# A change to a kernel

A Trainium2 kernel in raw Bass. Each change is traced through the code before it is run; then its result is given, and at the end why.

## The inputs

The reference program's inputs, by name, type and shape:

~~~text
x: float32 [8, 128, 256]
ctx_2048: float32 [8, 128, 256]
mask_SxS2_bc0: bool [128, 128]
mask_BxS2_bk0: bool [8, 128]
g_xattn: float32 [1]
g_ffn: float32 [1]
L0_xattn_Wq: float32 [256, 256]
L0_xattn_bq: float32 [256]
L0_xattn_Wk: float32 [64, 256]
L0_xattn_bk: float32 [64]
L0_xattn_Wv: float32 [64, 256]
L0_xattn_bv: float32 [64]
L0_xattn_Wo: float32 [256, 256]
L0_xattn_bo: float32 [256]
L0_ffn_router_w: float32 [256, 16]
L0_ffn_gate_w: float32 [16, 256, 96]
L0_ffn_up_w: float32 [16, 256, 96]
L0_ffn_down_w: float32 [16, 96, 256]
~~~

## The kernel

This version passes the check below. Parts that the changes do not touch are left out, as marked.

~~~python
import numpy as np
from contextlib import ExitStack
import concourse.bass as bass
from concourse import mybir
P = 128
NB = 8
L = 128
NT = NB * L
D = 256
DC = D // P
HD = 8
G = 8
R = 4
GH = G // 2
QR = GH * HD
NQ = 2
TH = NT // NQ
TPH = NB // NQ
E = 16
F = 96
EPS = 1e-5
BIG = float(2 ** 100)
SCALE = 1.0 / float(np.sqrt(np.float32(HD)))
VW = 32
KR = 3 * QR + 2 * G
SQ_BANK = (0, 1, 5)
KZ = 3
LEAD = 12
RAMP = (8, 9, 11, 13, 15, 17, 19)
CH = NB * G
FT = E * F // P
UL = 3
WR = 4
CR = 3
GUC = 2 * DC * P
C_ID, C_G, C_IOTA, C_EPS, C_MH, C_E, C_N = 0, 128, 144, 160, 168, 176, 180
# ... lines 37 to 41 left out
ALU = mybir.AluOpType
ACT = mybir.ActivationFunctionType
X = mybir.AxisListType.X
def group_of(i):
    return 2 * (i % 4) + i // 4
# ... lines 47 to 59 left out
def expert_rows():
    e = np.arange(2 * E)[:, None] % E
    return (np.arange(FT * P)[None, :] // F == e).astype(np.bool_)
def build(nc, x, ctx_in, m_qk, m_pad, g_x, g_f, Wq, bq, Wk, bk, Wv, bv, Wo, bo, Rw, Gw, Uw, Dw, consts, pick, out):
    es = ExitStack()
    with es:
        def sb(name, shape, dt=F32):
            return es.enter_context(nc.sbuf_tensor(name, shape, dt))
        def sem(name):
            return es.enter_context(nc.semaphore(name))
        cst = sb("cst", [P, C_N])
        ident = cst[:, C_ID:C_ID + P]
# ... lines 72 to 79 left out
        NQW, NKW = DC * D, DC * P
# ... lines 81 to 85 left out
        rw = [sb(f"rw{i}", [P, DC, P], F32R) for i in range(2)]
        xT = [sb(f"xT{i}", [P, DC, NT], F32R) for i in range(2)]
        cT = [sb(f"cT{i}", [P, DC, NT], F32R) for i in range(2)]
        NBC = 2 * R + 5
        bperm = sb("bperm", [NBC, P])
        bias = sb("bias", [P, 16])
        q4 = sb("q4", [P, 2, R, NT], F32R)
        k4 = sb("k4", [P, 2, NT], F32R)
        kz = sb("kz", [P, KZ, G, L], F32R)
        vT = sb("vT", [P, NT])
        vz = sb("vz", [P, NB, G, VW])
        mqk_u = sb("mqk_u", [P, L], U8)
        pad_u = sb("pad_u", [P, NB * L], U8)
        mqk = sb("mqk", [P, L])
        padf = sb("padf", [P, NB * L])
        cmask = sb("cmask", [P, NB, L], BF16)
        qc_lo = sb("qc_lo", [P, DC, TH], F32R)
        qc_hi = [xn[:, 0:TPH].bitcast(F32R).rearrange("p b d -> p (b d)").rearrange("p (c n) -> p c n", c=DC),
                 cT[0][:].rearrange("p c n -> p (c n)")[:, 0:DC * TH].rearrange("p (c n) -> p c n", c=DC)]
        bo_b = sb("bo_b", [P, D])
        gate = sb("gate", [P, 2])
        tg = sb("tg", [P, 2])
        stats = sb("stats", [P, NB, 6])
        mv = sb("mv", [P, NB, 2])
        vare = sb("vare", [P, NB])
        rstd = sb("rstd", [P, NB])
        nmr = sb("nmr", [P, NB])
        mneg = sb("mneg", [P, R, G])
        mt = sb("mt", [P, R, KR], F32R)
        pT = sb("pT", [P, 2, G // 2, R * L])
        o_sb = sb("o_sb", [P, R * L])
        rden = sb("rden", [P, R, G])
        an = sb("an", [P, G, R, HD])
        aT = [sb(f"aT{i}", [P, DC, L], F32R) for i in range(2)]
        s16 = vT
        sn = sb("sn", [P, NB, E])
        top = sb("top", [P, NB, 8])
        topi = sb("topi", [P, NB, 8], U32)
        topf = sb("topf", [P, NB, 8])
        dif = sb("dif", [P, NB])
        e2 = sb("e2", [P, NB])
        den2 = sb("den2", [P, NB])
        inv2 = sb("inv2", [P, NB])
        w1 = sb("w1", [P, NB])
# ... lines 130 to 133 left out
        p_flat = pT[:].rearrange("p h j n -> p (h j n)")
        q_flat = q4[:].rearrange("p h r n -> p (h r n)")
        act_g = p_flat[:, 0:2 * TH].rearrange("p (s n) -> p s n", s=2)
        h_su = p_flat[:, 2 * TH:(2 + UL) * TH].rearrange("p (s n) -> p s n", s=UL)
        h_all = p_flat[:, (2 + UL) * TH:(3 + UL) * TH]
        hh = q_flat[:, 0:2 * TH].rearrange("p (s n) -> p s n", s=2)
        hl = q_flat[:, 2 * TH:4 * TH].rearrange("p (s n) -> p s n", s=2)
        comb_t = sb("comb_t", [E, NT])
        c_rep = w_t[:, 0:CR * TH].bitcast(F32).rearrange("p (s n) -> p s n", s=CR)
        zero = sb("zero", [P, 1])
        def gu_view(t, flat):
            return t[:].rearrange(flat)[:, 0:WR * GUC].rearrange("p (s m c f) -> p s m c f", s=WR, m=2, c=DC)
# ... lines 146 to 149 left out
        comb_d = nc.dram_tensor("comb_d", (E, NT), F32).ap()
        bank = [es.enter_context(nc.psum_tensor(f"bank{i}", [P, 512], F32)) for i in range(8)]
# ... lines 152 to 156 left out
        d_out = sem("d_out")
        pool_init = sem("pool_init")
        pool_step = sem("pool_step")
        mask_ok = sem("mask_ok")
        xb_ok = sem("xb_ok")
        kz_ok = sem("kz_ok")
        d_rep = [sem(f"d_rep{i}") for i in range(CR)]
        rep_used = sem("rep_used")
        d_comb = [sem(f"d_comb{h}") for h in range(NQ)]
        var_ok = sem("var_ok")
        rstd_ok = sem("rstd_ok")
        xn_ok = sem("xn_ok")
        brow_ok = sem("brow_ok")
        d_qn = [sem(f"d_qn{r}") for r in range(R)]
        d_qc = [sem(f"d_qc{h}") for h in range(NQ)]
        d_kd = sem("d_kd")
        near_hi = sem("near_hi")
        far_hi = sem("far_hi")
        k_near = sem("k_near")
        q_near = sem("q_near")
        job_done = sem("job_done")
        job_hi = sem("job_hi")
        job_lo = sem("job_lo")
        q_lo = sem("q_lo")
        k_ok = sem("k_ok")
        v_ok = sem("v_ok")
        mt_ok = sem("mt_ok")
        s_done = sem("s_done")
        max_ok = sem("max_ok")
        m_parts = sem("m_parts")
        st_done = sem("st_done")
        p_done = sem("p_done")
# ... lines 189 to 204 left out
        PHASE_A = [("wkv",), ("c", 0, 0), ("c", 0, 1), ("wq",), ("x", 0, 0), ("x", 0, 1), ("bias",), ("kv", 0),
                   ("q", 0, 0), ("q", 0, 1), ("MT", 0)]
        AT_SLOT = {("vn", 0): 0, ("c", 1, 0): 0, ("c", 1, 1): 1, ("kv", 1): 3, ("x", 1, 0): 7, ("x", 1, 1): 8,
                   ("q", 1, 0): 9, ("q", 1, 1): 10, ("wo",): 12, ("vn", 1): 16}
        NORM_SLOT = {}
# ... lines 210 to 218 left out
        ROUTE = {"SC": (48, 73), "SN": (49, 75), "best": (51, 76), "weights": (53, 77), "CT": (55, 79)}
# ... lines 220 to 222 left out
        ORDER = [(t, h) for h in range(NQ) for t in range(WR)] + [(t, h) for t in range(WR, FT) for h in range(NQ)]
        LASTN = {t: max(n for n, (u, _) in enumerate(ORDER) if u == t) for t in range(FT)}
        UP_SLOT = {0: 64, 1: 66, 2: 70, 3: 74, 4: 77, 5: 80, 6: 81}
        WEIGH_SLOT = {0: 66, 1: 70, 2: 74, 3: 77, 4: 83}
        DOWN_SLOT = {0: 68, 1: 72, 2: 76, 3: 78}
        SLOTS = 84
        LATER = sorted(AT_SLOT, key=lambda j: AT_SLOT[j])
        JOBS = PHASE_A + LATER
        NA = len(PHASE_A)
# ... lines 232 to 237 left out
        ln = {j: n for n, j in enumerate(j for j in JOBS if j[0] not in ("MT", "q", "kv"))}
        def emptied(j):
            if j[0] == "MT":
                return mt_ok, j[1] + 1
            if j[0] == "q":
                return q_lo, DC * j[1] + j[2] + 1
            if j[0] == "kv":
                return k_ok, 2 * (j[1] + 1)
            return job_lo, ln[j] + 1
        A_BANK = (2, 3, 4, 5, 6, 7, 2, 4, 3, 6, 7, 7)
        BANK = {j: A_BANK[n] if n < NA else 6 + n % 2 for n, j in enumerate(JOBS)}
        def jbank(j):
            return bank[BANK[j]]
        def before(j):
            same = [k for k in JOBS[:jn[j]] if BANK[k] == BANK[j]]
            return same[-1] if same else None
        def issued(s):
            if s < 0:
                return G
            return RAMP[s] if s < len(RAMP) else min(CH, LEAD + s + 1)
        def ahead(s):
            return range(issued(s - 1), issued(s))
        def jobs_at(s):
            return [j for j in LATER if AT_SLOT.get(j) == s]
        def takes_at(s):
            return jobs_at(s - 1)
        def toks(t):
            return slice(t * L, (t + 1) * L)
        def half(h):
            return slice(h * TH, (h + 1) * TH)
        NEAR, FAR = slice(0, L), slice(L, TH)
        def pieces(t):
            out_, at = [], P * t
            while at < P * (t + 1):
                e = at // F
                n = min((e + 1) * F, P * (t + 1)) - at
                out_.append((e, at - e * F, at - e * F + n, at - P * t))
                at += n
            return out_
        block = es.enter_context(nc.Block())
        @block.sync
        def _(sp):
            sp.dma_start(x_sb[:, 0:2, :], x[0:2].rearrange("b p d -> p b d")).then_inc(d_x0, 16)
            sp.dma_start(x_sb[:, 2:TPH, :], x[2:TPH].rearrange("b p d -> p b d")).then_inc(d_x, 16)
            sp.dma_start(c_sb[:, 0:TPH, :], ctx_in[0:TPH].rearrange("b p d -> p b d")).then_inc(d_ctx, 16)
            sp.dma_start(wq_n[:], Wq.rearrange("(o p) d -> p o d", p=P)).then_inc(d_wq, 16)
# ... lines 284 to 291 left out
            sp.dma_start(bperm[2 * R + 2:2 * R + 3, :].rearrange("a (u n) -> a u n", u=2),
                         bv.rearrange("(a n) -> a n", a=1).unsqueeze(1).to_broadcast([1, 2, 64])).then_inc(d_b, 16)
            sp.dma_start(gate[:, 0:1], g_x.rearrange("(a n) -> a n", a=1).to_broadcast([P, 1])).then_inc(d_gate, 16)
            sp.dma_start(gate[:, 1:2], g_f.rearrange("(a n) -> a n", a=1).to_broadcast([P, 1])).then_inc(d_gate, 16)
            sp.dma_start(bo_b[:], bo.rearrange("(a n) -> a n", a=1).to_broadcast([P, D])).then_inc(d_bo, 16)
            sp.dma_start(pad_u[:], m_pad.rearrange("(a b) k -> a (b k)", a=1).to_broadcast([P, NB * L])).then_inc(d_mask, 16)
            sp.dma_start(mqk_u[:], m_qk).then_inc(d_mask, 16)
            def copy_near(r):
                sp.wait_ge(near_hi, 2 + 2 * (r + 1))
                sp.dma_start(q4[2 * QR:3 * QR, :, r, NEAR].bitcast(F32), q4[0:QR, :, r, NEAR].bitcast(F32)).then_inc(d_qn[r], 16)
            def spread_queries(h):
                at = FAR if h == 0 else slice(0, TH)
                to = slice(h * TH + at.start, h * TH + at.stop)
                if h == 0:
                    sp.wait_ge(far_hi, 2 + DC)
                else:
                    sp.wait_ge(job_hi, hn["q", 1, DC - 1] + 1)
                for k, qc in ((0, qc_hi[h]), (2, qc_hi[h]), (1, qc_lo[:])):
                    if k == 1:
                        sp.wait_ge(*emptied(("q", h, DC - 1)))
                    for i in range(4):
                        sp.dma_start(q4[k * QR:(k + 1) * QR, i % 2, i // 2::2, to].bitcast(F32),
                                     qc[i * QR:(i + 1) * QR, :, at].bitcast(F32)).then_inc(d_qc[h], 16)
            sp.wait_ge(d_x, 16)
            sp.dma_start(x_sb[:, TPH:NB, :], x[TPH:NB].rearrange("b p d -> p b d")).then_inc(d_x, 16)
            sp.wait_ge(d_ctx, 16)
            sp.dma_start(c_sb[:, TPH:NB, :], ctx_in[TPH:NB].rearrange("b p d -> p b d")).then_inc(d_ctx, 16)
            sp.dma_start(wo_n[:], Wo.rearrange("(o p) d -> p o d", p=P)).then_inc(d_wo, 16)
            sp.dma_start(rw_n[:], Rw.rearrange("(c p) e -> p c e", p=P)).then_inc(d_rw, 16)
            for r in range(R):
                copy_near(r)
            sp.wait_ge(far_hi, 2)
            sp.dma_start(k4[QR:2 * QR, :, FAR].bitcast(F32), k4[0:QR, :, FAR].bitcast(F32)).then_inc(d_kd, 16)
            spread_queries(0)
            sp.wait_ge(job_hi, hn["kv", 1] + 2)
            sp.dma_start(k4[QR:2 * QR, :, TH:NT].bitcast(F32), k4[0:QR, :, TH:NT].bitcast(F32)).then_inc(d_kd, 16)
            spread_queries(1)
            sp.wait_ge(job_done, jn["c", 1, 1] + 1)
            sp.wait_ge(mask_ok, 2)
            def load_tile(t):
                if t >= WR:
                    sp.wait_ge(wd_ok, t - WR + 1)
                s = t % WR
                for m, W in enumerate((Gw, Uw)):
                    for e, f0, f1, at in pieces(t):
                        sp.dma_start(raw_gu[:, s, m, :, at:at + f1 - f0],
                                     W[e, :, f0:f1].rearrange("(c p) f -> p c f", p=P)).then_inc(d_raw[s], 16)
                sp.dma_start(raw_d[:, s], Dw.rearrange("e f d -> (e f) d")[t * P:(t + 1) * P]).then_inc(d_raw[s], 16)
            def repeat_weights(n):
                t, h = ORDER[n]
                if t == 0:
                    sp.wait_ge(*emptied(("CT", h)))
                    sp.dma_start(comb_d[:, half(h)], comb_t[:, half(h)]).then_inc(d_comb[h], 16)
                    sp.wait_ge(d_comb[h], 16)
                if n >= CR:
                    sp.wait_ge(rep_used, n - CR + 1)
                for e, f0, f1, at in pieces(t):
                    sp.dma_start(c_rep[at:at + f1 - f0, n % CR],
                                 comb_d[e:e + 1, half(h)].to_broadcast([f1 - f0, TH])).then_inc(d_rep[n % CR], 16)
            for t in range(2 * WR):
                load_tile(t)
# ... lines 353 to 367 left out
        def _(pool):
            n_own = [0]
            def step(ins):
                n_own[0] += 1
                ins.then_inc(pool_step, 1)
                pool.wait_ge(pool_step, n_own[0])
            def inverse_deviation(k, t0, n):
                pool.wait_ge(var_ok, k + 1)
                step(pool.tensor_tensor(vare[:, t0:t0 + n], mv[:, t0:t0 + n, 1], cst[:, C_EPS:C_EPS + n], ALU.add))
                power = pool.tensor_tensor(rstd[:, t0:t0 + n], vare[:, t0:t0 + n], cst[:, C_MH:C_MH + n], ALU.pow)
                if k:
                    step(power)
                    step(pool.tensor_tensor(nmr[:, t0:t0 + n], mv[:, t0:t0 + n, 0], rstd[:, t0:t0 + n], ALU.mult))
                    pool.tensor_scalar(nmr[:, t0:t0 + n], nmr[:, t0:t0 + n], -1.0, None, ALU.mult).then_inc(rstd_ok, 1)
                else:
                    power.then_inc(rstd_ok, 1)
            pool.memset(k4[:].bitcast(F32), 1.0)
            pool.memset(zero[:], 0.0).then_inc(pool_init, 1)
            pool.memset(vz[:], 0.0).then_inc(pool_init, 1)
            pool.wait_ge(d_cst, 16)
            inverse_deviation(0, 0, TPH)
            pool.wait_ge(pool_init, 2)
            for sub in range(2):
                pool.memset(vz[:, :, sub::2, 16 * sub + HD:16 * sub + HD + 1], 1.0)
            pool.memset(mt[:].bitcast(F32), 0.0)
            pool.tensor_copy(ident_b[:], ident).then_inc(pool_init, 1)
            def separate_keys(b):
                if b >= KZ:
                    pool.wait_ge(st_done, G * (b - KZ + 1))
                s = b % KZ
                for hf in range(2):
                    if b < 2:
                        pool.wait_ge(k_near if b == 0 else k_ok, hf + 1)
                    if b in (1, TPH):
                        pool.wait_ge(d_kd, 16 * (1 + b // TPH))
                    g = slice(GH * hf, GH * (hf + 1))
                    ins = pool.tensor_tensor(
                        kz[0:KR, s, g],
                        k4[0:KR, hf, toks(b)].bitcast(F32).unsqueeze(1).to_broadcast([KR, GH, L]),
                        cst[0:KR, C_G + GH * hf:C_G + GH * (hf + 1)].unsqueeze(2).to_broadcast([KR, GH, L]), ALU.mult)
                    ins.then_inc(kz_ok, 1)
            pool.wait_ge(masks_f, 2)
            pool.tensor_tensor(cmask[:, 0], padf[:, 0:L], mqk[:], ALU.add).then_inc(mask_ok, 1)
            separate_keys(0)
            step(pool.tensor_scalar(padf[:, L:NB * L], pad_u[:, L:NB * L], -BIG, None, ALU.mult))
            pool.tensor_tensor(cmask[:, 1:NB], padf[:, L:NB * L].rearrange("p (b k) -> p b k", b=NB - 1),
                               mqk[:].unsqueeze(1).to_broadcast([P, NB - 1, L]), ALU.add).then_inc(mask_ok, 1)
            separate_keys(1)
            separate_keys(2)
            pool.wait_ge(tg_ok, 1)
            pool.wait_ge(d_bo, 16)
            step(pool.tensor_tensor(bo_b[:], bo_b[:], tg[:, 0:1].to_broadcast([P, D]), ALU.mult))
            inverse_deviation(1, TPH, TPH)
            def add_bias(b):
                pool.tensor_tensor(xb_sb[:, b], x_sb[:, b], bo_b[:], ALU.add).then_inc(xb_ok, 1)
            add_bias(0)
            add_bias(1)
            def split_weights(t):
# ... lines 426 to 431 left out
                if t >= WR:
                    pool.wait_ge(u_done, LASTN[t - WR] + 1)
                step(pool.tensor_tensor(w_gu[0][:, s], gu, zero[:].unsqueeze(2).unsqueeze(3).to_broadcast([P, 2, DC, P]), ALU.add))
                pool.tensor_tensor(w_gu[1][:, s], gu, w_gu[0][:, s].bitcast(F32), ALU.subtract).then_inc(w_ok, 1)
                if t >= WR:
                    pool.wait_ge(y_done, 2 * (LASTN[t - WR] + 1))
                step(pool.tensor_tensor(w_d[0][:, s], raw_d[:, s], zero[:].to_broadcast([P, D]), ALU.add))
                pool.tensor_tensor(w_d[1][:, s], raw_d[:, s], w_d[0][:, s].bitcast(F32), ALU.subtract).then_inc(wd_ok, 1)
            for b in range(NB):
                if b + KZ < NB:
                    if b + KZ == TPH:
                        pool.wait_ge(*emptied(("kv", 1)))
                    separate_keys(b + KZ)
                if b == 1:
# ... lines 446 to 452 left out
                if b in (TPH, NB - 1):
                    h = b // (NB - 1)
                    t4 = slice(h * TPH, (h + 1) * TPH)
                    pool.wait_ge(dif_ok, h + 1)
                    pool.tensor_tensor(e2[:, t4], cst[:, C_E:C_E + TPH], dif[:, t4], ALU.pow).then_inc(e2_ok, 1)
# ... lines 458 to 460 left out
        def _(sc):
# ... lines 462 to 464 left out
            def high(j):
                sc.wait_ge(job_done, jn[j] + 1)
                ps, k = jbank(j), j[0]
                if k == "wkv":
                    ins = nc.scalar.copy(wkv[0], ps[:, 0:NKW].rearrange("p (c n) -> p c n", c=DC))
                elif k == "wq":
                    for c in range(DC):
                        ins = nc.scalar.copy(wq[0][:, c].rearrange("p (r g d) -> p r g d", r=R, g=G),
                                             ps[:, c * D:(c + 1) * D].rearrange("p (g r d) -> p r g d", g=G, r=R))
                elif k == "wo":
                    ins = nc.scalar.copy(wo[0][:], ps[:].rearrange("p (c n) -> p c n", c=DC))
                elif k in ("c", "x"):
                    ins = nc.scalar.copy((cT if k == "c" else xT)[0][:, j[2], half(j[1])], ps[:])
                elif k == "kv":
                    for hf in range(2):
                        ins = nc.scalar.activation(k4[0:QR, hf, half(j[1])], ps[QR * hf:QR * (hf + 1), :],
                                                   ACT.Identity, bias=bias[QR * hf:QR * (hf + 1), 2 * R + hf:2 * R + hf + 1])
                        if hf == 0:
                            ins.then_inc(job_hi, 1)
                elif k == "q":
                    ins = nc.scalar.activation(qc_hi[1][:, j[2]], ps[:], ACT.Identity,
                                               bias=bias[:, 2 * R + 3 + j[2]:2 * R + 4 + j[2]])
                elif k == "MT":
                    rows = slice(3 * QR, KR)
                    src = ps[rows, :].rearrange("p (r q) -> p r q", r=R)
                    nc.scalar.copy(q4[rows, 0, :, toks(j[1])], src)
                    nc.scalar.copy(q4[rows, 1, :, toks(j[1])], src).then_inc(mt_ok, 1)
                    return
                elif k == "AT":
                    if j[1]:
                        sc.wait_ge(job_done, jn["WO", j[1] - 1] + 1)
                    ins = nc.scalar.copy(aT[0][:], ps[:, 0:D].rearrange("p (c q) -> p c q", c=DC))
                elif k == "YT":
                    ins = nc.scalar.copy(xT[0][:, :, toks(j[1])], ps[:, 0:D].rearrange("p (c q) -> p c q", c=DC))
                ins.then_inc(job_hi, 1)
            def keys_high(at, done):
                for hf in range(2):
                    nc.scalar.activation(k4[0:QR, hf, at], jbank(("kv", 0))[QR * hf:QR * (hf + 1), at],
                                         ACT.Identity, bias=bias[QR * hf:QR * (hf + 1), 2 * R + hf:2 * R + hf + 1]).then_inc(done, 1)
            def queries_near_high(c):
                sc.wait_ge(job_done, jn["q", 0, c] + 1)
                for i in range(4):
                    hf, r, src = i % 2, 2 * c + i // 2, QR * i
                    nc.scalar.activation(q4[0:QR, hf, r, NEAR], jbank(("q", 0, c))[src:src + QR, NEAR], ACT.Identity,
                                         bias=bias[src:src + QR, hf * R + r:hf * R + r + 1]).then_inc(near_hi, 1)
            def take_values(h):
                nc.scalar.activation(vT[64:128, half(h)], jbank(("kv", h))[64:128, :], ACT.Identity,
                                     bias=bias[64:128, 2 * R + 2:2 * R + 3]).then_inc(v_ok, 1)
            for j in PHASE_A:
                if j == ("kv", 0):
                    sc.wait_ge(d_gate, 32)
                    nc.scalar.activation(tg[:], gate[:], ACT.Tanh).then_inc(tg_ok, 1)
                    sc.wait_ge(*emptied(("bias",)))
                    sc.wait_ge(pool_init, 1)
                    sc.wait_ge(job_done, jn[j] + 1)
                    keys_high(NEAR, near_hi)
                    for c in range(DC):
                        queries_near_high(c)
                    sc.wait_ge(k_near, 2)
                    keys_high(FAR, far_hi)
                    take_values(0)
                    for c in range(DC):
                        sc.wait_ge(q_near, 2 * (c + 1))
                        nc.scalar.activation(qc_hi[0][:, c, FAR], jbank(("q", 0, c))[:, FAR], ACT.Identity,
                                             bias=bias[:, 2 * R + 3 + c:2 * R + 4 + c]).then_inc(far_hi, 1)
                if j in hn:
                    high(j)
            high(("MT", 0))
            def copy_o(b):
                sc.wait_ge(pv_done, 2 * b + 2)
                if b:
                    sc.wait_ge(job_done, jn["TO", b - 1] + 1)
                nc.scalar.copy(o_sb[:], bank[4][:]).then_inc(o_ok, 1)
            def normalise(k, t):
                sc.wait_ge(rstd_ok, k + 1)
                nc.scalar.activation(xn[:, t], x_sb[:, t], ACT.Identity, bias=nmr[:, t:t + 1], scale=rstd[:, t:t + 1]).then_inc(xn_ok, 1)
            def silu(n):
                sc.wait_ge(g_done, n + 1)
                if n >= 2:
                    sc.wait_ge(u_free, n - 1)
                nc.scalar.activation(act_g[:, n % 2], bank[0][:], ACT.Silu).then_inc(a_ok, 1)
# ... lines 546 to 574 left out
        def _(ve):
            n_own = [0]
            def own(ins):
                n_own[0] += 1
                return ins.then_inc(vec, 1)
            def settle():
                ve.wait_ge(vec, n_own[0])
            def statistics(t0, n):
                for t in range(t0, t0 + n):
                    own(nc.vector.bn_stats(stats[:, t], x_sb[:, t]))
                settle()
                for t in range(t0, t0 + n):
                    ins = nc.vector.bn_aggr(mv[:, t], stats[:, t])
                ins.then_inc(var_ok, 1)
            def normalise(k, t0, n):
                ve.wait_ge(rstd_ok, k + 1)
                for t in range(t0, t0 + n):
                    ins = nc.vector.tensor_scalar(xn[:, t], x_sb[:, t], mv[:, t, 0:1], rstd[:, t:t + 1],
                                                  ALU.subtract, ALU.mult)
                ins.then_inc(xn_ok, 1)
            def minus(dst, ps, hi):
                return nc.vector.tensor_tensor(dst, ps, hi.bitcast(F32), ALU.subtract)
            def minus_biased(dst, ps, col, hi):
                return nc.vector.scalar_tensor_tensor(dst, ps, col, hi.bitcast(F32), ALU.add, ALU.subtract)
            def keys_low(at, hi, n, done):
                for hf in range(2):
                    ve.wait_ge(hi, n + hf + 1)
                    if at == NEAR:
                        nc.vector.tensor_copy(k4[QR:2 * QR, hf, at], k4[0:QR, hf, at].bitcast(F32))
                    minus_biased(k4[2 * QR:3 * QR, hf, at], jbank(("kv", 0))[QR * hf:QR * (hf + 1), at],
                                 bias[0:QR, 2 * R + hf:2 * R + hf + 1], k4[0:QR, hf, at]).then_inc(done, 1)
            def queries_near_low(c, parts):
                for i in parts:
                    ve.wait_ge(near_hi, 2 + 4 * c + i + 1)
                    hf, r, src = i % 2, 2 * c + i // 2, QR * i
                    ins = minus_biased(q4[QR:2 * QR, hf, r, NEAR], jbank(("q", 0, c))[src:src + QR, NEAR],
                                       bias[0:QR, hf * R + r:hf * R + r + 1], q4[0:QR, hf, r, NEAR])
                    if hf:
                        ins.then_inc(q_near, 1)
            def queries_low(h, c, at):
                minus_biased(qc_lo[:, c, at], jbank(("q", h, c))[:, at], bias[:, 2 * R + 3 + c:2 * R + 4 + c],
                             qc_hi[h][:, c, at]).then_inc(q_lo, 1)
            def take(j):
# ... lines 618 to 635 left out
                elif k == "kv":
                    s = half(j[1])
                    for hf in range(2):
                        ve.wait_ge(job_hi, hn[j] + hf + 1)
                        minus_biased(k4[2 * QR:3 * QR, hf, s], ps[QR * hf:QR * (hf + 1), :],
                                     bias[0:QR, 2 * R + hf:2 * R + hf + 1], k4[0:QR, hf, s]).then_inc(k_ok, 1)
                    return
                elif k == "vn":
# ... lines 644 to 653 left out
                elif k == "TO":
                    b = j[1]
                    v = ps[:].rearrange("p (r g c) -> p r g c", r=R, c=VW // 2)
                    if b:
                        ve.wait_ge(*emptied(("TO", b - 1)))
                        ve.wait_ge(job_done, jn["AT", b - 1] + 1)
                    own(nc.vector.reciprocal(rden[:], v[:, :, :, HD]))
# ... lines 661 to 680 left out
                if k == "WO":
                    ve.wait_ge(*emptied(j))
                    statistics(j[1], 1)
            ve.wait_ge(d_x0, 16)
            for t in range(TPH):
                if t == 2:
                    ve.wait_ge(d_x, 16)
                own(nc.vector.bn_stats(stats[:, t], x_sb[:, t]))
            settle()
            for t in range(TPH):
# ... lines 691 to 698 left out
            nc.vector.tensor_copy(bperm[0:2 * R + 2, QR:P].rearrange("p (u n) -> p u n", n=QR),
                                  bperm[0:2 * R + 2, 0:QR].unsqueeze(1).to_broadcast([2 * R + 2, P // QR - 1, QR])).then_inc(brow_ok, 1)
            take(("x", 0, 0))
            take(("x", 0, 1))
# ... lines 703 to 706 left out
            ve.wait_ge(pool_init, 1)
            keys_low(NEAR, near_hi, 0, k_near)
            queries_near_low(0, (0, 1, 2, 3))
            def row_max(n):
                r, hf = n % G // 2, n % 2
                ve.wait_ge(s_done, n + 1)
                if n >= G:
                    ve.wait_ge(m_parts, n // G)
                nc.vector.tensor_reduce(mneg[:, r, 4 * hf:4 * hf + 4], bank[SQ_BANK[n % 3]][:].rearrange("p (g k) -> p g k", g=4),
                                        X, ALU.max, negate=True).then_inc(max_ok, 1)
            def max_parts(b):
                ve.wait_ge(max_ok, G * (b + 1))
                if b:
                    ve.wait_ge(job_done, jn["MT", b - 1] + 1)
                else:
                    ve.wait_ge(pool_init, 3)
                own(nc.vector.tensor_copy(mt[:, :, 3 * QR:3 * QR + G], mneg[:]))
                settle()
                nc.vector.tensor_tensor(mt[:, :, 3 * QR + G:KR], mneg[:], mt[:, :, 3 * QR:3 * QR + G].bitcast(F32), ALU.subtract).then_inc(m_parts, 1)
            def best_two(h):
                ve.wait_ge(*emptied(("SN", h)))
                tiles = range(h * TPH, (h + 1) * TPH)
                t4 = slice(h * TPH, (h + 1) * TPH)
                for t in tiles:
                    own(nc.vector.max(top[:, t], sn[:, t]))
                settle()
                nc.vector.tensor_tensor(dif[:, t4], top[:, t4, 1], top[:, t4, 0], ALU.subtract).then_inc(dif_ok, 1)
                for t in tiles:
                    own(nc.vector.max_index(topi[:, t], top[:, t], sn[:, t]))
                settle()
                own(nc.vector.tensor_copy(topf[:, t4, 0:2], topi[:, t4, 0:2]))
                settle()
                iota = cst[:, C_IOTA:C_IOTA + E].unsqueeze(1).to_broadcast([P, TPH, E])
                for i, cb in enumerate((cb1, cb2)):
                    own(nc.vector.tensor_tensor(cb[:, t4], iota, topf[:, t4, i].unsqueeze(2).to_broadcast([P, TPH, E]),
                                                ALU.is_equal))
            def expert_weights(h):
                t4 = slice(h * TPH, (h + 1) * TPH)
                ve.wait_ge(e2_ok, h + 1)
                own(nc.vector.tensor_scalar(den2[:, t4], e2[:, t4], 1.0, None, ALU.add))
                settle()
                own(nc.vector.reciprocal(inv2[:, t4], den2[:, t4]))
                settle()
                own(nc.vector.tensor_scalar(w1[:, t4], inv2[:, t4], tg[:, 1:2], None, ALU.mult))
                own(nc.vector.scalar_tensor_tensor(w2[:, t4], inv2[:, t4], tg[:, 1:2], e2[:, t4], ALU.mult, ALU.mult))
                settle()
                for cb, w in ((cb1, w1), (cb2, w2)):
                    own(nc.vector.tensor_tensor(cb[:, t4], cb[:, t4], w[:, t4].unsqueeze(2).to_broadcast([P, TPH, E]),
                                                ALU.mult))
                settle()
                nc.vector.tensor_tensor(comb[:, t4], cb1[:, t4], cb2[:, t4], ALU.add).then_inc(comb_ok, 1)
            def gated(n):
                ve.wait_ge(a_ok, n + 1)
                ve.wait_ge(u_done, n + 1)
                if n == 0:
                    ve.wait_ge(pv_done, 2 * NB)
                if n >= UL:
                    ve.wait_ge(rep_used, n - UL + 1)
                nc.vector.tensor_tensor(h_su[:, n % UL], act_g[:, n % 2], bank[1][:], ALU.mult).then_inc(u_free, 1)
            def weigh(n):
                ve.wait_ge(u_free, n + 1)
                ve.wait_ge(d_rep[n % CR], rep_count[n])
                if n:
                    ve.wait_ge(h_ok, n)
                nc.vector.tensor_tensor(h_all, h_su[:, n % UL], c_rep[:, n % CR], ALU.mult).then_inc(rep_used, 1)
                ve.wait_ge(rep_used, n + 1)
                if n >= 2:
                    ve.wait_ge(y_done, 2 * (n - 1))
                own(nc.vector.tensor_copy(hh[:, n % 2], h_all))
                settle()
                nc.vector.tensor_tensor(hl[:, n % 2], h_all, hh[:, n % 2].bitcast(F32), ALU.subtract).then_inc(h_ok, 1)
            for n in range(G):
                row_max(n)
                if n == 0:
                    queries_near_low(1, (0, 1))
                if n == 2:
                    queries_near_low(1, (2, 3))
                if n == 3:
                    for c in range(DC):
                        ve.wait_ge(far_hi, 2 + c + 1)
                        queries_low(0, c, FAR)
            max_parts(0)
            keys_low(FAR, far_hi, 0, k_ok)
            ve.wait_ge(d_x, 32)
            for s in range(SLOTS):
                if s < TPH:
                    own(nc.vector.bn_stats(stats[:, TPH + s], x_sb[:, TPH + s]))
                if s == TPH - 1:
                    settle()
                    for t in range(TPH, NB):
                        ins = nc.vector.bn_aggr(mv[:, t], stats[:, t])
                    ins.then_inc(var_ok, 1)
                if s == 20:
                    ve.wait_ge(pool_init, 4)
                    ve.wait_ge(d_rw, 16)
                    own(nc.vector.tensor_copy(rw[0][:, :, 0:E], rw_n[:]))
                    settle()
                    nc.vector.tensor_tensor(rw[1][:, :, 0:E], rw_n[:], rw[0][:, :, 0:E].bitcast(F32), ALU.subtract).then_inc(rw_ok, 1)
                for j in takes_at(s):
                    if j[0] != "MT":
# ... lines 807 to 810 left out
                for n in ahead(s):
                    row_max(n)
                    if n % G == G - 1:
                        max_parts(n // G)
                for h in range(NQ):
                    if s == ROUTE["best"][h]:
                        best_two(h)
# ... lines 818 to 827 left out
            for y in range(NB // 2):
                ve.wait_ge(y_done, 2 * (len(ORDER) - NQ + y // 2) + y % 2 + 1)
                for t in (2 * y, 2 * y + 1):
                    ins = nc.vector.tensor_tensor(x_sb[:, t], bank[2 + y][:, t % 2 * D:(t % 2 + 1) * D], x_sb[:, t], ALU.add)
                ins.then_inc(fin_ok, 1)
        @block.tensor
        def _(pe):
            def mm(dst, a, b, start, stop):
                return nc.tensor.matmul(dst, a, b, start=start, stop=stop, skip_group_check=True)
            def three(dst, st, mv_, chunks, first=True):
                terms = [(st[0], mv_[0]), (st[0], mv_[1]), (st[1], mv_[0])]
                last = None
                for c in range(chunks):
                    for k, (a, b) in enumerate(terms):
                        last = mm(dst, a(c), b(c), first and c == 0 and k == 0, c == chunks - 1 and k == 2)
                return last
            def job(j):
                if before(j) is not None:
                    pe.wait_ge(*emptied(before(j)))
                    if before(j)[0] == "kv":
                        pe.wait_ge(v_ok, before(j)[1] + 1)
# ... lines 849 to 853 left out
                elif k == "wkv":
                    pe.wait_ge(d_wkv, 32)
                    for c in range(DC):
                        ins = nc.tensor.transpose(ps[:, c * P:(c + 1) * P], wkv_n[:, c * P:(c + 1) * P], ident)
                elif k in ("wq", "wo"):
                    src = wq_n if k == "wq" else wo_n
                    pe.wait_ge(d_wq if k == "wq" else d_wo, 16)
                    for c in range(DC):
                        for o in range(DC):
                            ins = nc.tensor.transpose(ps[:, c * D + o * P:c * D + (o + 1) * P],
                                                      src[:, o, c * P:(c + 1) * P], ident)
                elif k in ("c", "x"):
                    _, h, c = j
                    if k == "c":
                        pe.wait_ge(d_ctx, 16 * (h + 1))
                    else:
                        pe.wait_ge(xn_ok, 1 + TPH * h)
                    src = c_sb if k == "c" else xn
                    for t in range(TPH):
                        ins = nc.tensor.transpose(ps[:, toks(t)], src[:, h * TPH + t, c * P:(c + 1) * P], ident)
                elif k == "vn":
                    pe.wait_ge(v_ok, j[1] + 1)
                    for b in range(TPH):
                        ins = nc.tensor.transpose(ps[:, b * 64:(b + 1) * 64], vT[64:128, toks(j[1] * TPH + b)],
                                                  ident[64:128, 64:128])
                elif k == "kv":
                    pe.wait_ge(*emptied(("c", j[1], 1)))
                    ins = three(ps[:], [lambda c, i=i: wkv[i][:, c] for i in range(2)],
                                [lambda c, i=i: cT[i][:, c, half(j[1])] for i in range(2)], DC)
                elif k == "q":
                    pe.wait_ge(*emptied(("x", j[1], 1)))
                    ins = three(ps[:], [lambda c, i=i: wq[i][:, c, j[2] * P:(j[2] + 1) * P] for i in range(2)],
                                [lambda c, i=i: xT[i][:, c, half(j[1])] for i in range(2)], DC)
                elif k == "MT":
                    pe.wait_ge(m_parts, j[1] + 1)
                    for r in range(R):
                        ins = nc.tensor.transpose(ps[0:KR, r * L:(r + 1) * L], mt[:, r].bitcast(F32), ident)
                elif k == "TO":
                    pe.wait_ge(o_ok, j[1] + 1)
                    for r in range(R):
                        ins = nc.tensor.transpose(ps[:, r * P:(r + 1) * P], o_sb[:, r * L:(r + 1) * L], ident)
                elif k == "AT":
                    pe.wait_ge(*emptied(("TO", j[1])))
                    a = an[:].rearrange("p g r d -> p (g r d)")
                    for c in range(DC):
                        ins = nc.tensor.transpose(ps[:, c * L:(c + 1) * L], a[:, c * P:(c + 1) * P], ident)
                elif k == "WO":
                    pe.wait_ge(*emptied(("AT", j[1])))
                    ins = three(ps[:, 0:D], [lambda c, i=i: aT[i][:, c] for i in range(2)],
                                [lambda c, i=i: wo[i][:, c] for i in range(2)], DC)
                elif k == "YT":
                    pe.wait_ge(xn_ok, 1 + TPH + j[1] + 1)
                    for c in range(DC):
                        ins = nc.tensor.transpose(ps[:, c * L:(c + 1) * L], xn[:, j[1], c * P:(c + 1) * P], ident)
                elif k == "SC":
                    pe.wait_ge(*emptied(("YT", (j[1] + 1) * TPH - 1)))
                    pe.wait_ge(rw_ok, 1)
                    ins = three(ps[:], [lambda c, i=i: rw[i][:, c] for i in range(2)],
                                [lambda c, i=i: xT[i][:, c, half(j[1])] for i in range(2)], DC)
                elif k == "SN":
                    pe.wait_ge(*emptied(("SC", j[1])))
                    for t in range(TPH):
                        ins = nc.tensor.transpose(ps[:, t * E:(t + 1) * E], s16[0:E, toks(j[1] * TPH + t)], ident[0:E, 0:E])
                elif k == "CT":
                    pe.wait_ge(comb_ok, j[1] + 1)
                    for t in range(TPH):
                        ins = nc.tensor.transpose(ps[0:E, toks(t)], comb[:, j[1] * TPH + t], ident)
                ins.then_inc(job_done, 1)
            for j in PHASE_A[:NA - 1]:
                job(j)
            def scores_q(n):
                b, r, hf = n // G, n % G // 2, n % 2
                if n >= 3:
                    pe.wait_ge(max_ok, n - 2)
                if n % G < 2:
                    pe.wait_ge(kz_ok, 2 * b + hf + 1)
                if b == 0 and hf == 0:
                    pe.wait_ge(q_near, r + 1)
                    pe.wait_ge(d_qn[r], 16)
                if n == G:
                    pe.wait_ge(mask_ok, 2)
                if n in (G, TPH * G):
                    pe.wait_ge(d_qc[b // TPH], 16 * 3 * 4)
                s, g4, ps = b % KZ, slice(4 * hf, 4 * hf + 4), bank[SQ_BANK[n % 3]]
                mm(ps[:], q4[0:3 * QR, hf, r, toks(b)], kz[0:3 * QR, s, g4].rearrange("p g k -> p (g k)"), True, False)
                mm(ps[:], ident_b[:], cmask[:, b].unsqueeze(1).to_broadcast([P, 4, L]), False, True).then_inc(s_done, 1)
            def scores_k(n):
                b, g = n // G, group_of(n % G)
                if n >= 2:
                    pe.wait_ge(p_done, n - 1)
                if g == 0:
                    pe.wait_ge(*emptied(("MT", b)))
                s, ps = b % KZ, bank[2 + n % 2][:].rearrange("p (r q) -> p r q", r=R)
                mm(ps, cmask[:, b], ident_b[:].unsqueeze(1).to_broadcast([P, R, L]), True, False)
                mm(ps, kz[0:KR, s, g], q4[0:KR, g // GH, :, toks(b)], False, True).then_inc(st_done, 1)
            def weigh_values(b, sub):
                pe.wait_ge(p_done, G * b + 4 * sub + 4)
                if sub == 0:
                    pe.wait_ge(*((o_ok, b) if b else emptied(("kv", 0))))
                for j in range(4):
                    ins = mm(bank[4][VW * j:VW * (j + 1), :], vz[:, b, 2 * j + sub], pT[:, sub, j], sub == 0, sub == 1)
                ins.then_inc(pv_done, 1)
            def up(n):
                t, h = ORDER[n]
                s = t % WR
                pe.wait_ge(w_ok, t + 1)
                pe.wait_ge(*emptied(("YT", (h + 1) * TPH - 1)))
                if n == 0:
                    pe.wait_ge(max_ok, CH)
                for m, done, free in ((0, g_done, a_ok), (1, u_done, u_free)):
                    if n:
                        pe.wait_ge(free, n)
                    three(bank[m][:], [lambda c, i=i: w_gu[i][:, s, m, c] for i in range(2)],
                          [lambda c, i=i: xT[i][:, c, half(h)] for i in range(2)], DC).then_inc(done, 1)
            def down(n):
# ... lines 969 to 976 left out
                for u in range(TPH):
                    ins = three(bank[2 + (h * TPH + u) // 2][:, u % 2 * D:(u % 2 + 1) * D],
                                [lambda c, i=i: (hh, hl)[i][:, n % 2, toks(u)] for i in range(2)],
                                [lambda c, i=i: w_d[i][:, s] for i in range(2)], 1, first=(t == 0 and u % 2 == 0))
                    if u % 2:
# ... lines 982 to 1008 left out
_INS = ['x', 'ctx_2048', 'mask_SxS2_bc0', 'mask_BxS2_bk0', 'g_xattn', 'g_ffn', 'L0_xattn_Wq', 'L0_xattn_bq',
        'L0_xattn_Wk', 'L0_xattn_bk', 'L0_xattn_Wv', 'L0_xattn_bv', 'L0_xattn_Wo', 'L0_xattn_bo',
        'L0_ffn_router_w', 'L0_ffn_gate_w', 'L0_ffn_up_w', 'L0_ffn_down_w']
def kernel(**inputs):
# ... lines 1013 to 1016 left out
    for name in _INS:
        a = np.ascontiguousarray(inputs[name])
        arrays[f"in_{name}"] = a
        args.append(nc.dram_tensor(f"in_{name}", a.shape, mybir.dt.from_np(a.dtype), kind="ExternalInput").ap())
    c = shape_constants()
    arrays["shape_constants"] = c
    args.append(nc.dram_tensor("shape_constants", c.shape, F32, kind="ExternalInput").ap())
    c = expert_rows()
    arrays["expert_rows"] = c
    args.append(nc.dram_tensor("expert_rows", c.shape, U8, kind="ExternalInput").ap())
    args.append(nc.dram_tensor("out_0", (NB, L, D), F32, kind="ExternalOutput").ap())
# ... lines 1028 to 1031 left out
~~~

## The check

Each version is built for the chip and then run in the instruction-level simulator with its race detector on. The run must end, and the outputs must be finite and agree with the reference within bounds. A version can fail by a data race, a semaphore race, a deadlock, NaN or inf, wrong values, a read of memory that it has not written, or a refusal by the build. The simulator fills memory that was never written with NaN and refuses most reads of bytes that still belong to an earlier tile.

## Change 1, to the kernel above

~~~diff
--- before.py
+++ after.py
@@ -111,7 +111,7 @@
         rstd = sb("rstd", [P, NB])
         nmr = sb("nmr", [P, NB])
         mneg = sb("mneg", [P, R, G])
-        mt = sb("mt", [P, R, KR], F32R)
+        mt = sb("mt", [P, R, P // R], F32R)
         pT = sb("pT", [P, 2, G // 2, R * L])
         o_sb = sb("o_sb", [P, R * L])
         rden = sb("rden", [P, R, G])
@@ -265,7 +265,7 @@
             return slice(t * L, (t + 1) * L)
         def half(h):
             return slice(h * TH, (h + 1) * TH)
-        NEAR, FAR = slice(0, L), slice(L, TH)
+        NEAR, FAR = slice(0, 2 * L), slice(2 * L, TH)
         def pieces(t):
             out_, at = [], P * t
             while at < P * (t + 1):
@@ -396,9 +396,9 @@
                     pool.wait_ge(st_done, G * (b - KZ + 1))
                 s = b % KZ
                 for hf in range(2):
-                    if b < 2:
+                    if b in (0, 2):
                         pool.wait_ge(k_near if b == 0 else k_ok, hf + 1)
-                    if b in (1, TPH):
+                    if b in (2, TPH):
                         pool.wait_ge(d_kd, 16 * (1 + b // TPH))
                     g = slice(GH * hf, GH * (hf + 1))
                     ins = pool.tensor_tensor(
@@ -485,10 +485,10 @@
                     ins = nc.scalar.activation(qc_hi[1][:, j[2]], ps[:], ACT.Identity,
                                                bias=bias[:, 2 * R + 3 + j[2]:2 * R + 4 + j[2]])
                 elif k == "MT":
-                    rows = slice(3 * QR, KR)
-                    src = ps[rows, :].rearrange("p (r q) -> p r q", r=R)
-                    nc.scalar.copy(q4[rows, 0, :, toks(j[1])], src)
-                    nc.scalar.copy(q4[rows, 1, :, toks(j[1])], src).then_inc(mt_ok, 1)
+                    for r in range(R):
+                        src = ps[r * P // R:r * P // R + 2 * G, 0:L].unsqueeze(1).to_broadcast([2 * G, 2, L])
+                        ins = nc.scalar.copy(q4[3 * QR:KR, :, r, toks(j[1])], src)
+                    ins.then_inc(mt_ok, 1)
                     return
                 elif k == "AT":
                     if j[1]:
@@ -720,9 +720,9 @@
                     ve.wait_ge(job_done, jn["MT", b - 1] + 1)
                 else:
                     ve.wait_ge(pool_init, 3)
-                own(nc.vector.tensor_copy(mt[:, :, 3 * QR:3 * QR + G], mneg[:]))
+                own(nc.vector.tensor_copy(mt[:, :, 0:G], mneg[:]))
                 settle()
-                nc.vector.tensor_tensor(mt[:, :, 3 * QR + G:KR], mneg[:], mt[:, :, 3 * QR:3 * QR + G].bitcast(F32), ALU.subtract).then_inc(m_parts, 1)
+                nc.vector.tensor_tensor(mt[:, :, G:2 * G], mneg[:], mt[:, :, 0:G].bitcast(F32), ALU.subtract).then_inc(m_parts, 1)
             def best_two(h):
                 ve.wait_ge(*emptied(("SN", h)))
                 tiles = range(h * TPH, (h + 1) * TPH)
@@ -781,11 +781,10 @@
                     queries_near_low(1, (0, 1))
                 if n == 2:
                     queries_near_low(1, (2, 3))
-                if n == 3:
-                    for c in range(DC):
-                        ve.wait_ge(far_hi, 2 + c + 1)
-                        queries_low(0, c, FAR)
             max_parts(0)
+            for c in range(DC):
+                ve.wait_ge(far_hi, 2 + c + 1)
+                queries_low(0, c, FAR)
             keys_low(FAR, far_hi, 0, k_ok)
             ve.wait_ge(d_x, 32)
             for s in range(SLOTS):
@@ -886,8 +885,7 @@
                                 [lambda c, i=i: xT[i][:, c, half(j[1])] for i in range(2)], DC)
                 elif k == "MT":
                     pe.wait_ge(m_parts, j[1] + 1)
-                    for r in range(R):
-                        ins = nc.tensor.transpose(ps[0:KR, r * L:(r + 1) * L], mt[:, r].bitcast(F32), ident)
+                    ins = nc.tensor.transpose(ps[:, 0:L], mt[:].rearrange("p r m -> p (r m)").bitcast(F32), ident)
                 elif k == "TO":
                     pe.wait_ge(o_ok, j[1] + 1)
                     for r in range(R):
@@ -932,7 +930,7 @@
                     pe.wait_ge(d_qn[r], 16)
                 if n == G:
                     pe.wait_ge(mask_ok, 2)
-                if n in (G, TPH * G):
+                if n in (2 * G, TPH * G):
                     pe.wait_ge(d_qc[b // TPH], 16 * 3 * 4)
                 s, g4, ps = b % KZ, slice(4 * hf, 4 * hf + 4), bank[SQ_BANK[n % 3]]
                 mm(ps[:], q4[0:3 * QR, hf, r, toks(b)], kz[0:3 * QR, s, g4].rearrange("p g k -> p (g k)"), True, False)
@@ -941,6 +939,8 @@
                 b, g = n // G, group_of(n % G)
                 if n >= 2:
                     pe.wait_ge(p_done, n - 1)
+                if n == 1:
+                    pe.wait_ge(*emptied(("q", 0, 0)))
                 if g == 0:
                     pe.wait_ge(*emptied(("MT", b)))
                 s, ps = b % KZ, bank[2 + n % 2][:].rearrange("p (r q) -> p r q", r=R)
~~~

### Trace

1. The diff, hunk by hunk.
 - `mt` shrinks from [128, 4, 112] to [128, 4, 32].
 - `NEAR` becomes columns 0:256 and `FAR` 256:512. This touches `k4`, `q4`, `qc_lo`, `qc_hi[0]` and banks 3, 4 and 6.
 - `separate_keys`: the `k_ok` and first `d_kd` waits move from b=1 to b=2.
 - ACT "MT": four copies `ps[32r:32r+16, 0:128]` to `q4[96:112, :, r, toks]`, with `mt_ok` on the last.
 - `max_parts` writes columns 0:8 and 8:16 of `mt`.
 - `queries_low(0, c, FAR)` moves from after `row_max(3)` to after `max_parts(0)`.
 - PE "MT": one 128x128 transpose instead of four.
 - `scores_q`: the first `d_qc` wait moves from n=8 to n=16.
 - `scores_k`: n=1 waits for `emptied(("q", 0, 0))`, which is `q_lo` >= 1.

2. Is the new `mt` fully written before the transpose? `pool.memset(mt[:].bitcast(F32), 0.0)` covers all 128 columns, and `max_parts(0)` waits `pool_init` >= 3, whose third increment is the later Pool copy. Columns 16:32 of each r stay zero. Later blocks wait `job_done` of the previous MT before rewriting. This closes.

3. Do the MT values land in the same places? Transposed row 32r+m holds column m of `mt[:, r]`: m 0..7 high, 8..15 low. The copy puts row 32r+m at q4 row 96+m, for both halves and that r. Formerly column 96+m went to row 96+m. For r=3 the source is partitions 96:112. The sources start at 0, 32, 64 and 96, and the destination at 96. The step-0 broadcast is in a free dimension of a read, and ACT may read PSUM. The transpose output is 512 bytes per partition in one bank. `mt_ok` sits on the last copy of ACT's FIFO, and the next user of bank 7 waits for it. Closed.

4. Are block 1 queries complete before `scores_q(8)`? Rows 0:32 come from ACT, with `near_hi` reaching 10. Rows 32:64 come from DVE, with `q_near` reaching 4. Rows 64:96 come from `copy_near(r)`, on `d_qn[r]`. PE waits `q_near` r+1 and `d_qn[r]` for r=0..3 during block 0, and those instructions now cover 256 columns. Block 2 starts at n=16, exactly where `d_qc[0]` >= 192 (12 DMAs) is waited. Closed by `if n in (2 * G, TPH * G)`.

5. Are block 1 keys complete? Pool waits `k_near` 1 and 2 in `separate_keys(0)`. The DVE `tensor_copy` under `at == NEAR` fills rows 32:64 for both blocks. Block 2 waits `k_ok` 1 and 2 and `d_kd` 16*(1+0)=16. Block 3 follows on Pool, and block 4 waits `d_kd` 32. The data is covered.

6. Does the moved `queries_low` leave bank 3 open? `scores_k(0)` writes bank 2, and `scores_k(1)` writes bank 3. MT no longer implies that q(0,0) was consumed, but the added wait on `q_lo` 1 does. `queries_low(0,0)` itself follows `far_hi` 3. Bank 6 is q(0,1); its next job goes through `before` and `q_lo` 2. Bank 4 waits `k_ok` 2. Concurrent ACT and DVE reads of bank 4 in the near phase fall in different 32-partition quadrants, and in the far phase DVE reads it only after `far_hi` 4. Closed.

7. Could a cycle form? DVE reaches `queries_low` after row_max 0..7, which need only block 0 keys and `d_qn`, issued on SP ahead of its `q_lo` wait. ACT reaches `far_hi` 4 after `q_near` 4, produced after `row_max(2)`. Pool stands at `separate_keys(2)` until `k_ok`, having already supplied blocks 0 and 1. No cycle appears.

8. The moved `d_kd` wait needs its semaphore traced. Two DMAs increment it: the FAR copy after `far_hi` 2, and the TH:NT copy after `sp.wait_ge(job_hi, hn["kv", 1] + 2)`. SP never waits on `d_kd` between them. What keeps the second DMA's increments out of Pool's wait for 16?

9. Before the change the chain was: `separate_keys(1)` passes `d_kd` 16, `kz_ok` reaches 3, `scores_q(8)` waits for it, then PE reaches kv(1). RAMP issues n=8 in slot 1, and kv(1) is at slot 3. So the second DMA was ordered after the wait.

10. After the change the wait is in `separate_keys(2)`, and its `kz_ok` 5 is first needed by `scores_q(16)`. RAMP gives slot 2: 9,10; slot 3: 11,12; slot 4: 13,14; slot 5: 15,16. So kv(1), at slot 3, comes before it. kv(1) also waits for c(1,1), whose DVE take at slot 2 involves row maxima only up to block 1, hence `kz_ok` 4 at most. Neither PE nor DVE passes on the `d_kd` observation before kv(1).

11. Is there another path? `scores_q(8)` still waits `mask_ok` 2, but Pool raises that before `separate_keys(1)`. Pool's `rstd_ok` 2 follows `separate_keys(2)`, and ACT's `normalise(1, t)` waits for it. That would order the second DMA only if ACT normalises before `high(("kv", 1))`. The ACT slot loop and the filling of `NORM_SLOT` are left out. The statistics feeding it reach `var_ok` 2 only in DVE slot 3, and the consumer x(1,0) is at slot 7, so a normalisation ahead of the kv(1) copy looks less likely than one after it.

12. Does DMA order help? Both copies are issued from SP, but the Trainium skill's DMA page says completion is not FIFO per issuing engine, and that two in-flight DMAs sharing a semaphore can fill each other's count. `d_x` and `d_ctx` have an SP wait between their two halves; `d_kd` has none.

13. Weighing: data layout, values, banks and progress all close. What remains is Pool's `d_kd` >= 16, which on the printed lines can be met partly by the second key copy, since the ordering through `scores_q(8)` is gone. It is a fault of ordering, not a certain wrong value. The forecast is a semaphore race report, tempered by the unseen ACT schedule.

Verdict before the run: it fails with a semaphore race (chance of passing: 37 in 100).

### Result

The version failed with a semaphore race.

~~~text
SemaphoreRace: SP (I-100) increments semaphore 138:d_kd from 16 to 32 and is not ordered after Pool (I-297)'s wait for it >= 16, which can be met by SP (I-84) (incremented it to 16) and also by this update: on hardware the wait may pass after either.
~~~

## Trying a fix

Steps 8 to 12 found it: I-297 is Pool's `d_kd` wait for 16, I-84 the FAR copy, I-100 the `TH:NT` copy. The repair can order I-100 after that wait or after I-84's completion; an SP wait gives the latter, independent of slots.

~~~diff
--- before.py
+++ after.py
@@ -324,4 +324,5 @@
             sp.dma_start(k4[QR:2 * QR, :, FAR].bitcast(F32), k4[0:QR, :, FAR].bitcast(F32)).then_inc(d_kd, 16)
             spread_queries(0)
+            sp.wait_ge(d_kd, 16)
             sp.wait_ge(job_hi, hn["kv", 1] + 2)
             sp.dma_start(k4[QR:2 * QR, :, TH:NT].bitcast(F32), k4[0:QR, :, TH:NT].bitcast(F32)).then_inc(d_kd, 16)
~~~

SP issues the second copy only after `d_kd` has reached 16, so its increments come after those that Pool's wait counts, and 16 can then mean only the FAR copy. That copy waits for `far_hi` 2 and nothing behind it on SP, so no cycle arises. `d_qc` already has one semaphore per half. The remaining risk is a second race hidden by the first, in the unseen slot loops; it weighs little. Chance of passing: 88 in 100.

The patched version passed the check.

The patched version passed (not run on a chip). SP now waits for 16 on `d_kd` before the `TH:NT` copy, so that copy's increments follow the ones that Pool's first wait counts. This cures the fault and keeps every line of the change. It gives up any overlap of the second key copy with the first, and it holds back SP's later instructions if the first is late. No second race showed.

## Why change 1 failed

For a wait for at least a count, another increment is safe when it is ordered after the wait, or after the increments that the wait counted. The message applies this rule, and the Trainium skill's DMA page gives the hazard of two DMAs in flight on one semaphore.

Before the change, `scores_q(8)` in slot 1 supplied the first kind of order. Without it Pool could read stale `FAR` key rows (not run).

The trace in hindsight. The forecast was right. Steps 8 to 10 decided it, and their counts recount correctly.

Step 7 is false in "need only block 0 keys and `d_qn`": `scores_q` also waits for `q_near` r+1 for b=0 and hf=0, and for `max_ok` from n=3. DVE supplies both earlier in its order, so no cycle follows.

Steps 9 and 10 rest on slot tables, with the PE slot loop left out. Step 11 guessed at the left-out ACT loop; the result settles that no path through `rstd_ok` orders the second copy after the wait. The patched version keeps the moved waits, the `mt` layout and the widened `NEAR`, which supports steps 2 to 7 on those points.

To carry over. When a wait on a semaphore shared by two DMAs moves to a later loop trip, retrace from that wait to the issue of the second DMA; if no chain remains, and the second DMA is not ordered after the first one's completion either, its increments can meet the first wait.
